# A change to a kernel

A Trainium2 kernel in raw Bass. Each change is traced through the code before it is run; then its result is given, and at the end why.

## The inputs

The reference program's inputs, by name, type and shape:

~~~text
L0_attn_x: float32 [4, 1024, 256]
L0_attn_Wq: float32 [256, 256]
L0_attn_Wk: float32 [256, 256]
L0_attn_Wv: float32 [256, 256]
L0_attn_Wo: float32 [256, 256]
L0_attn_quadrant_weights: float32 [4]
L0_ffn_fast_b: float32 [16, 16]
L0_ffn_w_fc: float32 [1024, 256]
L0_ffn_w_proj: float32 [256, 1024]
L0_ffn_u: float32 [1024, 16]
L0_ffn_v: float32 [16, 256]
L0_ffn_gate: float32 []
L1_attn_A: float32 [256, 16, 16]
L1_attn_Bm: float32 [256, 16]
L1_attn_Cm: float32 [256, 16]
L1_attn_Dm: float32 [256]
L1_attn_ln_w: float32 [256]
L1_attn_ln_b: float32 [256]
L1_attn_W_out: float32 [256, 256]
L1_attn_b_out: float32 [256]
L1_ffn_Wg: float32 [256, 16]
L1_ffn_bg: float32 [16]
L1_ffn_bias: float32 [16]
L1_ffn_W1: float32 [16, 256, 512]
L1_ffn_b1: float32 [16, 512]
L1_ffn_W2: float32 [16, 512, 256]
L1_ffn_b2: float32 [16, 256]
~~~

## The kernel

This version passes the check below. Parts that the changes do not touch are left out, as marked.

~~~python
from contextlib import ExitStack
import concourse.bass as bass
from concourse import mybir
F32 = mybir.dt.float32
BF16 = mybir.dt.bfloat16
F32R = mybir.dt.float32r
I32 = mybir.dt.int32
U32 = mybir.dt.uint32
ALU = mybir.AluOpType
ACT = mybir.ActivationFunctionType
AX = mybir.AxisListType.X
ds = bass.ds
P = 128
BATCH, SEQ, D = 4, 1024, 256
T = BATCH * SEQ
NT = T // P
DK = D // P
CT = 4
CW = CT * P
NC = T // CW
BANK = 512
EPS = 1e-5
H, HD = 16, 16
HH = HD // 2
HG = 4
# ... lines 26 to 35 left out
RING = 3
E = 16
EH = 512
EK = EH // P
MT = (2 * T + E * (P - 1)) // P
class ChunkNorm:
    def __init__(self, nc, sem, sbuf, stack, name, src):
        self.nc, self.src = nc, src
# ... lines 44 to 76 left out
def chunks(eng, body, first=False):
# ... lines 78 to 90 left out
class Count:
    def __init__(self, sem):
        self.sem, self.n = sem, 0
    def mark(self, ins):
        ins.then_inc(self.sem, 1)
        self.n += 1
    def wait(self, eng):
        eng.wait_ge(self.sem, self.n)
def transformer_kernel(nc, ins, out, stop="end"):
# ... lines 100 to 105 left out
    out_tiles = out_rows.rearrange("(t p) d -> p t d", p=P)
# ... lines 107 to 109 left out
    def sem(name):
        phase_sems.append(nc.alloc_semaphore(name))
        return phase_sems[-1]
# ... lines 113 to 115 left out
            def _(pool):
                nc.clear_and_free_semaphores(phase_sems)
        phase_sems.clear()
    def sbuf(stack, name, shape, dt=F32):
        return stack.enter_context(nc.sbuf_tensor(name, shape, dt))
    with outer:
        ps = outer.enter_context(nc.psum_tensor("ps", [P, 8, BANK], F32))
        X = sbuf(outer, "X", [P, NT, D])
        ident = sbuf(outer, "ident", [P, P])
        identb = sbuf(outer, "identb", [P, P], BF16)
        pqk = nc.dram_tensor("qk_parts", [2, PARTS, DK, P, T], BF16, kind="Internal").ap()
        mid = ExitStack()
        with mid:
            ffw = FeedForwardWeights(sbuf, mid)
            with ExitStack() as st:
# ... lines 131 to 133 left out
                def load_qk(sp, u, r):
                    b, g = u // UPB, u % UPB
                    for side, pairs in ((1, PAIR_Q), (0, PAIR_K)):
                        for j, part in enumerate(pairs):
                            src = pqk.rearrange("s a k p t -> s a (k p) t").rearrange("s a (g h c) t -> s a g c h t", h=HG, c=HD)
                            sp.dma_start(KQ[r][j * HD:(j + 1) * HD, side],
                                         src[1 - side, part, ds(g, 1), :, :, ds(SEQ * b, SEQ)].rearrange("g c h t -> (g c) h t")).then_inc(kq_loaded[r], 16)
                with ExitStack() as s1:
# ... lines 142 to 162 left out
                    stored = [sem(f"parts_stored{h}") for h in range(2)]
                    with nc.Block() as block:
# ... lines 165 to 172 left out
                            def body(c, h):
                                if isinstance(c, int) and c == NC - 2:
                                    for h2 in range(2):
                                        sp.wait_ge(stored[h2], 16 * (NC // 2))
                                    for u in range(2):
                                        load_qk(sp, u, u)
                                sp.wait_ge(lo_ready, 2 * DK * (c + 2))
                                sp.sem_inc(parts_turn, 1)
                                sp.dma_start(pqk[:, :, :, :, ds(CW * c, CW)].rearrange("s a k p n -> p (s a k) n"),
                                             parts[:, h].rearrange("p s a k n -> p (s a k) n")).then_inc(stored[h], 16)
# ... lines 183 to 186 left out
                        def _(pool):
# ... lines 188 to 190 left out
                            for m in (ident, identb):
                                nc.gpsimd.affine_select(out=m[:], in_=m[:], compare_op=ALU.not_equal, fill=1.0, base=0,
                                                        pattern=[[-1, P]], channel_multiplier=1).then_inc(id_ready, 1)
# ... lines 194 to 201 left out
                            def body(c, h):
                                if more(c, 2):
                                    norm.root(pool, c + 2, h)
                                for m in range(2 * DK):
                                    pool.wait_ge(mid_ready, 2 * DK * c + m + 1)
                                    nc.gpsimd.tensor_tensor(part(h, m, 2), rest[:, m], part(h, m, 1), op=ALU.subtract).then_inc(lo_ready, 1)
                            chunks(pool, body)
                        @block.vector
                        def _(dve):
# ... lines 211 to 215 left out
                            steps = Count(quad_steps)
# ... lines 217 to 249 left out
                            def body(c, h):
                                if more(c, 1):
                                    norm.apply(dve, c + 1, 1 - h, lambda k: xn[:, 1 - h, k])
                                if more(c, 2):
                                    stats(c + 2, h)
                                for m in range(2 * DK):
                                    dve.wait_ge(hi_ready, 2 * DK * c + m + 1)
                                    dve.wait_ge(lo_ready, 2 * DK * c + m + 1)
                                    nc.vector.tensor_tensor(rest[:, m], ps[:, 2 + m], part(h, m, 0), op=ALU.subtract).then_inc(rest_ready, 1)
                                if more(c, 1):
                                    low(c + 1, 1 - h)
# ... lines 261 to 330 left out
                        def _(sp):
                            sp.dma_start(out_tiles, tiles).then_inc(done, 16)
                            sp.wait_ge(done, 16)
# ... lines 334 to 348 left out
class FeedForwardWeights:
# ... lines 350 to 364 left out
        self.f_loaded, self.p_loaded, self.small_loaded, self.mags, self.steps = (
            sem(n) for n in ("wf_loaded", "wp_loaded", "lowrank_loaded", "ffn_mags", "ffn_steps"))
# ... lines 367 to 370 left out
        for dst, src in ((self.u, u), (self.fb, fb), (self.v, v), (self.gate, gate.partition_broadcast(P)), (self.wo, wo)):
# ... lines 372 to 379 left out
    def quantise(self, nc, pool, above):
        sc, steps = self.sc, Count(self.steps)
        def step(ins):
            steps.mark(ins)
            steps.wait(pool)
# ... lines 385 to 414 left out
            def _(pool):
                with pool.Fori(0, NC // 2) as i:
                    for h in range(2):
                        c = 2 * i + h
                        pool.wait_ge(at_tr, c + 1)
                        nc.gpsimd.tensor_copy(flat(stage[:, h]), flat(ATT[:, ds(CT * c, CT), :])).then_inc(staged, 1)
# ... lines 421 to 428 left out
                def body(c, h):
                    act.wait_ge(at_tr, c + 3)
                    nc.scalar.copy(flat(aT[0][:, h]), two(0)).then_inc(ah_ready, 1)
# ... lines 432 to 455 left out
                def body(c, h):
                    if more(c, 1):
                        low(c + 1, 1 - h)
                    dve.wait_ge(o_done, c + 1)
                    chunk = flat(X[:, ds(CT * c, CT), :])
                    nc.vector.tensor_tensor(chunk, two(2 + 2 * h), chunk, op=ALU.add).then_inc(o_added, 1)
# ... lines 462 to 518 left out
def feed_forward(nc, sem, sbuf, ps, X, ident, ffw):
    wfT, wpT, pscale = ffw.wfT, ffw.wpT, ffw.pscale
    with ExitStack() as st:
        with ExitStack() as s1:
# ... lines 523 to 534 left out
            with nc.Block() as block:
                @block.gpsimd
                def _(pool):
# ... lines 538 to 541 left out
                    def add(c):
# ... lines 543 to 545 left out
                    def body(c, h):
                        if not (isinstance(c, int) and c < 2):
                            add(c - 2)
                        if more(c, 2):
                            norm.root(pool, c + 2, h)
# ... lines 551 to 603 left out
                    def body(c, h):
                        for m in range(FK):
                            act.wait_ge(h_done, FK * c + m + 1)
                            act.wait_ge(s_ready, FK * c + m + 1)
                            nc.scalar.activation(relu[:, m % 2], ps[:, 2 + m % HB], ACT.Relu).then_inc(relu_ready, 1)
                            if m > 0:
                                sq_high(c, h, m - 1)
                        sq_high(c, h, FK - 1)
                        if more(c, 1):
                            high(c + 1, 1 - h)
# ... lines 614 to 624 left out
                    def body(c, h):
                        pe.wait_ge(xl_ready, c + 1)
                        for m in range(FK):
                            pe.wait_ge(relu_ready, FK * c + m + 1)
                            todo = [p for dk in range(DK) for p in split_products([w[:, dk, m * P:(m + 1) * P] for w in wfT], [x[:, h, dk] for x in xT])]
                            for j, (w, x) in enumerate(todo):
                                last = nc.tensor.matmul(ps[:, 2 + m % HB], w, x, start=(j == 0), stop=(j == len(todo) - 1))
                            last.then_inc(h_done, 1)
                        if more(c, 1):
                            turn(c + 1, 1 - h)
                        if not is_first(c):
                            outputs(c - 1, 1 - h)
# ... lines 637 to 647 left out
N = 16
GC = P // N
NG = D // GC
SLOT = 4
# ... lines 652 to 656 left out
def ssm(nc, sem, sbuf, ps, X, ident, a_in, bm_in, cm_in, dm_in, lnw_in, lnb_in, wout_in, bout_in, by_k):
    zline = nc.dram_tensor("toeplitz_lines", [D, 2 * P], F32, kind="Internal").ap()
    NB = NG // SLOT
    HS = SLOT // 2
    W = GC * NT
    with ExitStack() as st:
# ... lines 663 to 666 left out
        with ExitStack() as s0:
# ... lines 668 to 698 left out
            x_steps, hmz, xs_ready, g_done, g_steps, T_done, T_kept, ks_done, hs_ready, hm_ready, y_done, y_kept = (
# ... lines 700 to 704 left out
            stored = [sem(f"z_stored{z}") for z in range(2)]
            loaded = [[sem(f"t_loaded{z}{j}") for j in range(SLOT)] for z in range(2)]
# ... lines 707 to 727 left out
            with nc.Block() as block:
# ... lines 729 to 762 left out
                def _(pool):
# ... lines 764 to 770 left out
                    nc.gpsimd.affine_select(out=mask[:], in_=mask[:], compare_op=ALU.is_ge, fill=0.0, base=0,
                                            pattern=[[-N, GC]], channel_multiplier=1).then_inc(mz, 1)
                    pool.wait_ge(mz, 2)
                    nc.gpsimd.affine_select(out=mask[:], in_=mask[:], compare_op=ALU.is_ge, fill=0.0, base=N - 1,
                                            pattern=[[N, GC]], channel_multiplier=-1).then_inc(mask_ready, 1)
                    pool.wait_ge(t_steps, 1)
                    nc.gpsimd.affine_select(out=turned[:], in_=turned[:], compare_op=ALU.not_equal, fill=1.0, base=1 - P,
                                            pattern=[[1, P]], channel_multiplier=1).then_inc(t_steps, 1)
# ... lines 779 to 781 left out
                    def body(made, used):
# ... lines 783 to 797 left out
                        tiles = ds(NT // NB * b, NT // NB)
# ... lines 799 to 801 left out
                def _(dve):
# ... lines 803 to 830 left out
                    def keep_level(b, z, l):
                        m = 1 << l
                        for h in range(2):
                            if l <= LEVELS:
                                dve.wait_ge(lv[h], LV * b + l + 2)
                                src, dst = pair(0, h), of_pair(W1, h)
# ... lines 837 to 849 left out
                    def beside_first(l):
                        if l < NC:
                            norm.stats(dve, l, l % 2)
                        if 0 < l <= NC:
                            tiles = slice(CT * (l - 1), CT * l)
# ... lines 855 to 884 left out
                    def body(made, used):
                        if made is not None:
                            build(made[0])
                        for l in range(LEVELS + 2):
                            if made is not None:
                                keep_level(*made, l)
                            if used is not None:
                                recur(used[0], l)
                            else:
                                beside_first(l)
                    batches(dve, body)
                @block.scalar
                def _(act):
# ... lines 898 to 904 left out
                    def keep_level(b, z, l):
                        m = 1 << l
                        for h in range(2):
                            act.wait_ge(lv[h], LV * b + l + 2)
                            src, dst = pair(1, h), of_pair(W2, h)
# ... lines 910 to 927 left out
                    def body(made, used):
                        if made is not None:
                            b = made[0]
                            for h in range(2):
                                act.wait_ge(lv[h], LV * b + 1)
                                nc.scalar.copy(of_pair(W2, h)[:, :, P:2 * P], pair(1, h)[:, :, 0:P]).then_inc(w2r[h], 1)
                        for l in range(LEVELS + 2):
                            if made is not None:
                                keep_level(*made, l)
                            if used is not None:
                                recur(used[0], l)
                    batches(act, body)
                @block.tensor
                def _(pe):
# ... lines 942 to 964 left out
                    def recur(b, z, l):
# ... lines 966 to 975 left out
                        elif 2 + NS <= l < 4 + NS:
                            p = l - 2 - NS
                            if p == 0:
                                pe.wait_ge(y_kept, 2 * b + 2)
                            for j in slots(p):
                                pe.wait_ge(loaded[z][j], 16 * (b // 2) + 16)
# ... lines 982 to 1038 left out
        ssm_output(nc, sem, sbuf, ps, X, Y, ident, woT, lnwb, turned)
def toeplitz(line):
    a = line.rearrange("a c n -> (a c) n")
    return bass.AP(tensor=a.tensor, offset=a.offset, ap=[[1, P], *a.ap])
def ssm_output(nc, sem, sbuf, ps, X, Y, ident, woT, lnwb, turned):
    with ExitStack() as st:
        yn = sbuf(st, "yn", [P, 2, CT, D])
        gT = sbuf(st, "gT", [P, 2, DK, CW])
        norm = ChunkNorm(nc, sem, sbuf, st, "lny", Y)
        n_tr, g_ready, o_done, o_added = (sem("so_" + n) for n in ("n_tr", "g_ready", "done", "added"))
        with nc.Block() as block:
            @block.gpsimd
            def _(pool):
                norm.start(pool)
                for c in range(2):
                    norm.root(pool, c, c)
                def body(c, h):
                    if more(c, 2):
                        norm.root(pool, c + 2, h)
                chunks(pool, body)
            @block.vector
            def _(dve):
                dve.sem_inc(o_added, 2)
# ... lines 1062 to 1064 left out
                def body(c, h):
                    if more(c, 2):
                        norm.stats(dve, c + 2, h)
                    if more(c, 1):
                        if not is_first(c):
                            dve.wait_ge(n_tr, c)
                        norm.apply(dve, c + 1, 1 - h, lambda k: yn[:, 1 - h, k])
                    if not is_first(c):
                        add(c - 1, 1 - h)
                def add(c, h):
                    dve.wait_ge(o_done, c + 1)
                    chunk = X[:, ds(CT * c, CT), :].rearrange("p k d -> p (k d)")
                    nc.vector.tensor_tensor(chunk, ps[:, 4 + 2 * h:6 + 2 * h].rearrange("p a n -> p (a n)"), chunk, op=ALU.add).then_inc(o_added, 1)
# ... lines 1078 to 1080 left out
            def _(act):
                def body(c, h):
                    act.wait_ge(n_tr, c + 1)
                    act.wait_ge(o_added, c + 1)
                    for dk in range(DK):
                        nc.scalar.activation(gT[:, h, dk], ps[:, 2 * h + dk], ACT.Gelu, bias=lnwb[:, 1, dk:dk + 1], scale=lnwb[:, 0, dk:dk + 1]).then_inc(g_ready, 1)
                chunks(act, body)
            @block.tensor
            def _(pe):
# ... lines 1090 to 1097 left out
                def body(c, h):
                    if more(c, 1):
                        turn(c + 1, 1 - h)
                    pe.wait_ge(g_ready, DK * (c + 1))
                    pe.wait_ge(o_added, c + 1)
                    for k in range(CT):
                        for dk in range(DK):
                            last = nc.tensor.matmul(ps[:, 4 + 2 * h + k // 2, (k % 2) * D:(k % 2 + 1) * D], gT[:, h, dk, k * P:(k + 1) * P], woT[:, dk],
                                                    start=(dk == 0 and k % 2 == 0), stop=(dk == DK - 1), skip_group_check=True)
                    last.then_inc(o_done, 1)
# ... lines 1108 to 1122 stand in the diff
            xT = sbuf(s0, "e_xT", [P, 2, DK, CW])
            wg = sbuf(s0, "wg", [P, DK, E])
            bgb = sbuf(s0, "bgb", [P, 2, E])
            b1r = sbuf(s0, "b1r", [E * EK, P])
            L, hot1, hot2, tmp, C = (sbuf(s0, "r_" + n, [P, NT, E]) for n in ("logits", "hot1", "hot2", "tmp", "sums"))
# ... lines 1128 to 1137 stand in the diff
            in_lane = sbuf(s0, "r_in_lane", [P, 2, PLACES, P], BF16)
            in_tile = sbuf(s0, "r_in_tile", [P, 2, PLACES, 2, MT], BF16)
            is_tile = sbuf(s0, "r_is_tile", [P, 2, PLACES, MT], BF16)
            tab = sbuf(s0, "r_tab", [P, MT])
            held = xT[:].rearrange("p h k n -> p (h k n)")[:, 0:MT * E].rearrange("p (m e) -> p m e", e=E)
            ended = sbuf(s0, "r_ended", [P, MT])
            ne = sbuf(s0, "r_ne", [P, 4, E])
            ni = sbuf(s0, "r_ni", [P, 2, E], I32)
            ei, ti = sbuf(s0, "r_ei", [P, E], I32), sbuf(s0, "r_ti", [P, MT], I32)
# ... lines 1147 to 1149 left out
            norm = ChunkNorm(nc, sem, sbuf, s0, "ln4", X)
            small, x_tr, xT_ready, lg_done, b1_tr, b1_kept, r_steps, r_exp, c_ready, c_done, iotas = (
                sem("r_" + n) for n in ("small_loaded", "x_tr", "xT_ready", "logits_done", "b1_tr", "b1_kept", "steps", "exp", "consts", "counted", "iotas"))
            hot_ready, gap_ready, one_hot, with_part, with_tile, summed = (sem("r_" + n) for n in ("hot_ready", "gap_ready", "one_hot", "with_part", "with_tile", "summed"))
            stored = [sem(f"r_stored{h}") for h in range(2)]
# ... lines 1155 to 1157 left out
            with nc.Block() as block:
                @block.sync
                def _(sp):
# ... lines 1161 to 1164 left out
                    for h in range(2):
                        sp.sem_inc(stored[h], 16)
                    for c in range(NC):
                        sp.wait_ge(norm.ready, c + 1)
                        sp.dma_start(xrows[CW * c:CW * (c + 1)].rearrange("(k p) d -> p k d", p=P), xc[:, c % 2]).then_inc(stored[c % 2], 16)
# ... lines 1170 to 1173 left out
                    for h in range(2):
                        sp.wait_ge(stored[h], 16 * (NC // 2 + 1))
                @block.gpsimd
                def _(pool):
                    nc.gpsimd.memset(ones[:], 1.0).then_inc(c_ready, 1)
                    pool.wait_ge(c_ready, 1)
                    nc.gpsimd.affine_select(out=before[:], in_=ones[:], compare_op=ALU.is_ge, fill=0.0, base=-1,
                                            pattern=[[1, P]], channel_multiplier=-1).then_inc(c_ready, 1)
                    nc.gpsimd.iota(ei[:], pattern=[[1, E]], base=-E, channel_multiplier=0).then_inc(iotas, 1)
# ... lines 1183 to 1189 stand in the diff
                    def body(c, h):
                        if more(c, 2):
                            norm.root(pool, c + 2, h)
# ... lines 1193 to 1199 stand in the diff
                def _(dve):
                    norm.stats(dve, 0, 0)
                    norm.stats(dve, 1, 1)
                    norm.apply(dve, 0, 0, lambda k: xc[:, 0, k])
                    def body(c, h):
                        if more(c, 2):
                            norm.stats(dve, c + 2, h)
                        if more(c, 1):
                            dve.wait_ge(x_tr, c + 1)
                            dve.wait_ge(stored[1 - h], 16 * ((c + 1) // 2) + 16)
                            norm.apply(dve, c + 1, 1 - h, lambda k: xc[:, 1 - h, k])
                    chunks(dve, body)
                    dve.wait_ge(b1_tr, 1)
                    nc.vector.tensor_copy(b1T[:], ps[:, 7, 0:E * EK]).then_inc(b1_kept, 1)
                    steps = Count(r_steps)
                    def step(ins):
                        steps.mark(ins)
                        steps.wait(dve)
# ... lines 1218 to 1225 stand in the diff
                    dve.wait_ge(lg_done, NC)
                    step(nc.vector.tensor_tensor(L[:], ps[:, 4].rearrange("p (t e) -> p t e", e=E), of_e(bgb[:, 0]), op=ALU.add))
                    step(nc.vector.tensor_tensor(L[:], L[:], of_e(bgb[:, 1]), op=ALU.add))
                    for s, hot in enumerate((hot1, hot2)):
                        step(nc.vector.reduce_max(top[:, s], L[:], AX))
                        step(nc.vector.tensor_tensor(tmp[:], L[:], of_t(top[:, s]), op=ALU.is_equal))
                        step(nc.vector.tensor_tensor(tmp[:], tmp[:], of_e(ef[:]), op=ALU.mult))
                        step(nc.vector.tensor_reduce(at[:, s], tmp[:], AX, ALU.min))
                        step(nc.vector.tensor_tensor(hot[:], of_t(at[:, s]), of_e(ef[:]), op=ALU.is_equal))
                        if s == 0:
                            step(nc.vector.scalar_tensor_tensor(L[:], hot[:], -3e38, L[:], op0=ALU.mult, op1=ALU.add))
                    nc.vector.tensor_tensor(chosen[:], hot1[:], hot2[:], op=ALU.add).then_inc(hot_ready, 1)
# ... lines 1238 to 1252 left out
                    while d < E:
                        steps.mark(nc.vector.tensor_tensor(ne[:, y, d:E], ne[:, x, d:E], ne[:, x, 0:E - d], op=ALU.add))
# ... lines 1255 to 1259 left out
                    step(nc.vector.tensor_tensor(S[:], a[:], tot, op=ALU.subtract))
                    step(nc.vector.tensor_tensor(S[:], S[:], pre, op=ALU.add))
                    step(nc.vector.tensor_tensor(S[:], S[:], of_e(ne[:, 3]), op=ALU.add))
# ... lines 1263 to 1269 stand in the diff
                    step(nc.vector.tensor_copy(at2[:], split[:]))
                    def rows(n, s, i):
                        dve.wait_ge(summed, n + 1)
                        some = slice(i, i + PLACES)
                        nc.vector.tensor_tensor(is_tile[:, s], tile_no[:].unsqueeze(1).broadcast_to([P, PLACES, MT]),
                                                at2[:, 0, s, some].unsqueeze(2).broadcast_to([P, PLACES, MT]), op=ALU.is_equal).then_inc(one_hot, 1)
                        nc.vector.tensor_tensor(in_lane[:, s], lane[:].unsqueeze(1).broadcast_to([P, PLACES, P]),
                                                at2[:, 1, s, some].unsqueeze(2).broadcast_to([P, PLACES, P]), op=ALU.is_equal).then_inc(one_hot, 1)
                    places(rows)
                    step(nc.vector.tensor_tensor(held, ne[:, x].unsqueeze(1).broadcast_to([P, MT, E]), tf[:].unsqueeze(2).broadcast_to([P, MT, E]), op=ALU.is_le))
# ... lines 1280 to 1282 left out
                    step(nc.vector.tensor_scalar(ex[:, 2], ex[:, 1], 1.0, None, ALU.add))
                    step(nc.vector.reciprocal(weight[:, 0], ex[:, 2]))
                    step(nc.vector.tensor_tensor(weight[:, 1], ex[:, 1], weight[:, 0], op=ALU.mult))
# ... lines 1286 to 1292 stand in the diff
                        act.wait_ge(x_tr, c + 2)
                        nc.scalar.copy(xT[:, h].rearrange("p k n -> p (k n)"), ps[:, 2 * h:2 * h + 2].rearrange("p a n -> p (a n)")).then_inc(xT_ready, 1)
                    chunks(act, body)
                    act.wait_ge(gap_ready, 1)
                    nc.scalar.activation(ex[:, 1], ex[:, 0], ACT.Exp).then_inc(r_exp, 1)
                    def parts(n, s, i):
                        act.wait_ge(one_hot, 2 * n + 1)
                        nc.scalar.activation(in_tile[:, s, :, 0], is_tile[:, s], ACT.Copy, scale=part_no[:]).then_inc(with_part, 1)
                    places(parts)
                @block.tensor
                def _(pe):
                    pe.wait_ge(small, 64)
                    nc.tensor.transpose(ps[:, 7, 0:E * EK], b1r[:], ident[0:E * EK, 0:E * EK]).then_inc(b1_tr, 1)
                    pe.sem_inc(x_tr, 1)
# ... lines 1307 to 1313 left out
                    def body(c, h):
                        if more(c, 1):
                            turn(c + 1, 1 - h)
                        pe.wait_ge(xT_ready, c + 1)
                        for k in range(CT):
                            for dk in range(DK):
                                last = nc.tensor.matmul(ps[:, 4, ds(E * (CT * c + k), E)], xT[:, h, dk, k * P:(k + 1) * P], wg[:, dk],
                                                        start=(dk == 0), stop=(dk == DK - 1), skip_group_check=True)
                        last.then_inc(lg_done, 1)
# ... lines 1323 to 1328 left out
                    pe.sem_inc(summed, 2)
                    def add(n, s, i):
# ... lines 1331 to 1333 left out
                        for j in range(PLACES):
                            last = nc.tensor.matmul(ps[:, 0, 0:2 * MT], in_lane[:, s, j], in_tile[:, s, j].rearrange("p a m -> p (a m)"),
                                                    start=(n == 0 and j == 0), stop=(n == 2 * NT // PLACES - 1 and j == PLACES - 1))
                        last.then_inc(summed, 1)
                    places(add)
        with ExitStack() as s1:
            AHEAD = 4
            xin = sbuf(s1, "e_xin", [P, AHEAD, D])
            xT = sbuf(s1, "e_xinT", [P, 2, DK, P])
            w1 = sbuf(s1, "e_w1", [P, 2, DK, EH])
            hT = sbuf(s1, "e_hiddenT", [P, 2, EK, P])
# ... lines 1345 to 1379 stand in the diff
                    def fetch(k, r):
                        pool.wait_ge(xt_done, k + 1)
                        pool.sem_inc(fetch_turn, 1)
                        nc.gpsimd.tensor_copy(index[:, r:r + 1], token[:, ds(k, 1)]).then_inc(index_ready, 1)
# ... lines 1384 to 1390 stand in the diff
                        z = r % 2
                        act.wait_ge(xt_done, k + AHEAD + 1)
                        nc.scalar.copy(xT[:, z].rearrange("p k n -> p (k n)"), ps[:, XT_BANK[z], 0:D]).then_inc(xt_kept, 1)
                        if not is_first(k):
                            half(k - 1, 1 - z)
                        if not (isinstance(k, int) and k == MT - 1):
                            first_weights(k + 1, 1 - z)
                    def first_weights(k, z):
                        e = of_tile(act, k)
                        nc.scalar.copy(w1[:, z].rearrange("p k h -> p (k h)"), W1[:, ds(e, 1)].rearrange("p a k h -> p (a k h)")).then_inc(w1_kept, 1)
                    def half(k, z):
                        e = of_tile(act, k)
                        act.wait_ge(ht_done, k + 1)
                        for j in range(HK):
                            nc.scalar.activation(hT[:, z, j], ps[:, HA_BANK[z], j * P:(j + 1) * P], ACT.Relu, bias=b1T[:, ds(EK * e + j, 1)]).then_inc(hta_kept, 1)
                    act.wait_ge(w_loaded[0], 16 * NC)
                    first_weights(0, 0)
                    tiles(act, body)
                    half(MT - 1, (MT - 1) % 2)
                @block.vector
                def _(dve):
                    def outputs(k, r):
# ... lines 1413 to 1419 stand in the diff
                        e = of_tile(dve, k)
                        dve.wait_ge(ht_done, k + 1)
                        for j in range(HK, EK):
                            nc.vector.tensor_scalar(hT[:, z, j], ps[:, HB_BANK[z], (j - HK) * P:(j - HK + 1) * P], b1T[:, ds(EK * e + j, 1)], 0.0, ALU.add, ALU.max).then_inc(htb_kept, 1)
                        if is_first(k):
                            dve.wait_ge(b2_loaded, 16)
                        else:
                            outputs(k - 1, r - 1)
# ... lines 1428 to 1430 left out
                def _(pe):
                    def turn_x(k, r):
                        z = r % 2
                        pe.wait_ge(x_loaded[r], 16 * (k // AHEAD) + 16)
                        for dk in range(DK):
                            last = nc.tensor.transpose(ps[:, XT_BANK[z], dk * P:(dk + 1) * P], xin[:, r, dk * P:(dk + 1) * P], ident[:])
                        last.then_inc(xt_done, 1)
                    def second(k, z):
                        e = of_tile(pe, k)
                        pe.wait_ge(y_kept, k + 1)
                        pe.wait_ge(hta_kept, HK * (k + 1))
                        pe.wait_ge(htb_kept, HK * (k + 1))
                        for j in range(EK):
                            last = nc.tensor.matmul(ps[:, Y_BANK[z], 0:D], hT[:, z, j], W2[:, ds(e, 1), j, :].rearrange("p a d -> p (a d)"), start=(j == 0), stop=(j == EK - 1))
                        last.then_inc(m2_done, 1)
                    def body(k, r):
                        z = r % 2
                        pe.wait_ge(w1_kept, k + 1)
                        pe.wait_ge(xt_kept, k + 1)
# ... lines 1450 to 1454 left out
                        last.then_inc(ht_done, 1)
                        if not (isinstance(k, int) and k == MT - 1):
                            turn_x(k + 1, (r + 1) % AHEAD)
                        if not is_first(k):
                            second(k - 1, 1 - z)
                    pe.sem_inc(y_kept, 2)
                    pe.wait_ge(w_loaded[1], 16 * NC)
                    turn_x(0, 0)
# ... lines 1463 to 1507 stand in the diff
    PR = sbuf(stack, "PR", [P, 2, HG, SEQ])
    VO = sbuf(stack, "VO", [P, KT, HG, 2 * HD])
    OT = sbuf(stack, "OT", [P, SEQ])
# ... lines 1511 to 1519 left out
    row_loaded = [sem(f"row_loaded{r}") for r in range(RING)]
# ... lines 1521 to 1525 left out
    order = [(h, q, k) for h in range(HG) for q in range(QT) for k in range(QC)]
# ... lines 1527 to 1532 left out
    place = {event: e for e, event in enumerate(events)}
# ... lines 1534 to 1546 left out
    with nc.Block() as block:
        @block.vector
        def _(dve):
# ... lines 1550 to 1569 left out
            def heads_out(u, r):
                for k in range(2):
# ... lines 1572 to 1576 left out
                    nc.vector.tensor_tensor(
                        V[:, ds(QT * b + QT // 2 * k, QT // 2), ds(HG * HD * g, HG * HD)].rearrange("p q (h c) -> p q h c", h=HG),
                        o[:, :, :, 0:HD], rec[:, k].unsqueeze(3).broadcast_to([P, QT // 2, HG, HD]), op=ALU.mult).then_inc(att_steps, 1)
# ... lines 1580 to 1625 left out
        def _(pool):
            nc.gpsimd.memset(KQ[RING - 1][KROWS:AROWS, 0].rearrange("p h n -> p (h n)"), 1.0).then_inc(ones_ready, 1)
            pool.wait_ge(ones_ready, 1)
            pool.wait_ge(ready, 1)
            def unit(at):
# ... lines 1631 to 1633 left out
                pool.sem_inc(vo_turn, 1)
# ... lines 1635 to 1661 left out
        def _(pe):
            def bank_read(u, e):
                while True:
# ... lines 1665 to 1667 left out
                    kind, t = events[e]
# ... lines 1669 to 1767 left out
~~~

## The check

Each version is built for the chip and then run in the instruction-level simulator with its race detector on. The run must end, and the outputs must be finite and agree with the reference within bounds. A version can fail by a data race, a semaphore race, a deadlock, NaN or inf, wrong values, a read of memory that it has not written, or a refusal by the build. The simulator fills memory that was never written with NaN and refuses most reads of bytes that still belong to an earlier tile.

## Change 1, to the kernel above

~~~diff
--- before.py
+++ after.py
@@ -1108,15 +1108,15 @@
                 chunks(pe, body)
 def moe(nc, sem, sbuf, ps, X, ident, out_tiles, wg_in, bg_in, bias_in, w1_in, b1_in, w2_in, b2_in):
     xrows = nc.dram_tensor("expert_inputs", [T, D], F32, kind="Internal").ap()
-    ysort = nc.dram_tensor("outputs_by_expert", [MT * P, D], F32, kind="Internal").ap()
+    y_rows = nc.dram_tensor("expert_outputs", [(1 + 2) * T, D], F32, kind="Internal").ap()
     with ExitStack() as st:
         W1 = sbuf(st, "eW1", [P, E, DK, EH])
         W2 = sbuf(st, "eW2", [P, E, EK, D])
         b1T = sbuf(st, "b1T", [P, E * EK])
-        slot = sbuf(st, "slot", [P, 2, NT], U32)
         weight = sbuf(st, "weight", [P, 2, NT])
         owner = sbuf(st, "owner", [P, MT], I32)
-        token = sbuf(st, "token", [P, MT], U32)
+        token = sbuf(st, "token", [P, MT], I32)
+        y_row = sbuf(st, "y_row", [P, MT], I32)
         w_loaded = [sem(f"e_w_loaded{q}") for q in range(2)]
         with ExitStack() as s0:
             xc = sbuf(s0, "e_xn", [P, 2, CT, D])
@@ -1128,10 +1128,10 @@
             top, at = (sbuf(s0, "r_" + n, [P, 2, NT]) for n in ("top", "at"))
             ex = sbuf(s0, "r_exp", [P, 3, NT])
             PLACES = 8
-            ai, pi, ci = (sbuf(s0, "r_" + n, [P, w], I32) for n, w in (("ai", P), ("pi", 1), ("ci", NT)))
+            ai, pi, ci = (sbuf(s0, "r_" + n, [P, w], I32) for n, w in (("ai", P), ("pi", 1), ("ci", 2 * NT)))
             lane = sbuf(s0, "r_lane", [P, P], BF16)
             tile_no = sbuf(s0, "r_tile_no", [P, MT], BF16)
-            part_no, token_tile = sbuf(s0, "r_part_no", [P, 1]), sbuf(s0, "r_token_tile", [P, NT], BF16)
+            part_no, row_tile = sbuf(s0, "r_part_no", [P, 1]), sbuf(s0, "r_row_tile", [P, 2, NT], BF16)
             place = sbuf(s0, "r_place", [P, 2, NT], I32)
             split = sbuf(s0, "r_split", [P, 2, 2, NT], I32)
             at2 = sbuf(s0, "r_at2", [P, 2, 2, NT], BF16)
@@ -1183,7 +1183,7 @@
                     nc.gpsimd.iota(ti[:], pattern=[[1, MT]], base=0, channel_multiplier=0).then_inc(iotas, 1)
                     nc.gpsimd.iota(ai[:], pattern=[[1, P]], base=0, channel_multiplier=0).then_inc(iotas, 1)
                     nc.gpsimd.iota(pi[:], pattern=[[1, 1]], base=0, channel_multiplier=1).then_inc(iotas, 1)
-                    nc.gpsimd.iota(ci[:], pattern=[[1, NT]], base=0, channel_multiplier=0).then_inc(iotas, 1)
+                    nc.gpsimd.iota(ci[:], pattern=[[1, 2 * NT]], base=NT, channel_multiplier=0).then_inc(iotas, 1)
                     norm.start(pool)
                     for c in range(2):
                         norm.root(pool, c, c)
@@ -1193,7 +1193,7 @@
                     chunks(pool, body)
                     def tiles(n, s, i):
                         pool.wait_ge(one_hot, 2 * n + 1)
-                        nc.gpsimd.tensor_tensor(in_tile[:, s, :, 1], is_tile[:, s], token_tile[:, i:i + PLACES].unsqueeze(2).broadcast_to([P, PLACES, MT]),
+                        nc.gpsimd.tensor_tensor(in_tile[:, s, :, 1], is_tile[:, s], row_tile[:, s, i:i + PLACES].unsqueeze(2).broadcast_to([P, PLACES, MT]),
                                                 op=ALU.mult).then_inc(with_tile, 1)
                     places(tiles)
                 @block.vector
@@ -1218,8 +1218,9 @@
                     of_e = lambda v: v.unsqueeze(1).broadcast_to([P, NT, E])
                     of_t = lambda v: v.unsqueeze(2).broadcast_to([P, NT, E])
                     dve.wait_ge(iotas, 5)
-                    for dst, src in ((lane, ai), (tile_no, ti), (part_no, pi), (token_tile, ci)):
+                    for dst, src in ((lane, ai), (tile_no, ti), (part_no, pi)):
                         steps.mark(nc.vector.tensor_copy(dst[:], src[:]))
+                    steps.mark(nc.vector.tensor_copy(row_tile[:].rearrange("p s t -> p (s t)"), ci[:]))
                     steps.mark(nc.vector.tensor_copy(ef[:], ei[:]))
                     step(nc.vector.tensor_copy(tf[:], ti[:]))
                     dve.wait_ge(small, 64)
@@ -1263,7 +1264,6 @@
                     for s, hot in enumerate((hot1, hot2)):
                         step(nc.vector.tensor_tensor(tmp[:], hot[:], S[:], op=ALU.mult))
                         step(nc.vector.reduce_sum(at[:, s], tmp[:], AX))
-                    steps.mark(nc.vector.tensor_copy(slot[:], at[:]))
                     step(nc.vector.tensor_copy(place[:], at[:]))
                     steps.mark(nc.vector.tensor_scalar(split[:, 0], place[:], P.bit_length() - 1, None, ALU.arith_shift_right))
                     step(nc.vector.tensor_scalar(split[:, 1], place[:], P - 1, None, ALU.bitwise_and))
@@ -1286,7 +1286,8 @@
                     dve.wait_ge(summed, 2 + 2 * NT // PLACES)
                     step(nc.vector.tensor_copy(tab[:], ps[:, 0, 0:MT]))
                     step(nc.vector.scalar_tensor_tensor(tab[:], ps[:, 0, MT:2 * MT], float(P), tab[:], op0=ALU.mult, op1=ALU.add))
-                    step(nc.vector.tensor_copy(token[:], tab[:]))
+                    step(nc.vector.tensor_copy(y_row[:], tab[:]))
+                    step(nc.vector.tensor_scalar(token[:], y_row[:], T - 1, None, ALU.bitwise_and))
                 @block.scalar
                 def _(act):
                     def body(c, h):
@@ -1345,35 +1346,30 @@
             y = sbuf(s1, "e_y", [P, 2, D])
             b2b = sbuf(s1, "b2b", [P, E, D])
             index = sbuf(s1, "e_index", [P, AHEAD], U32)
-            index_ready, fetch_turn = sem("e_index_ready"), sem("e_x_turn")
+            y_index = sbuf(s1, "e_y_index", [P, 2], U32)
+            index_ready, y_index_ready, fetch_turn = sem("e_index_ready"), sem("e_y_index_ready"), sem("e_x_turn")
             x_loaded = [sem(f"e_x_loaded{r}") for r in range(AHEAD)]
             stored = [sem(f"e_y_stored{z}") for z in range(2)]
-            b2_loaded, w1_kept, xt_done, xt_kept, ht_done, hta_kept, htb_kept, m2_done, y_kept, y_turn = (
-                sem("e_" + n) for n in ("b2_loaded", "w1_kept", "xt_done", "xt_kept", "ht_done", "hta_kept", "htb_kept", "m2_done", "y_kept", "y_turn"))
+            b2_loaded, w1_kept, xt_done, xt_kept, ht_done, hta_kept, htb_kept, m2_done, y_kept = (
+                sem("e_" + n) for n in ("b2_loaded", "w1_kept", "xt_done", "xt_kept", "ht_done", "hta_kept", "htb_kept", "m2_done", "y_kept"))
             assert AHEAD % 2 == 0
+            FIRST = AHEAD + 1
             XT_BANK, HA_BANK, HB_BANK, Y_BANK = (0, 7), (1, 2), (3, 4), (5, 6)
             HK = EK // 2
             of_tile = lambda eng, k: eng.value_load(owner[0:1, ds(k, 1)] if not isinstance(k, int) else owner[0:1, k:k + 1], min_val=0, max_val=E - 1)
             def tiles(eng, body):
-                body(0, 0)
-                with eng.Fori(0, (MT - 1) // AHEAD) as i:
-                    for r in range(1, AHEAD + 1):
+                turns = (MT - 1 - FIRST) // AHEAD
+                for k in range(FIRST):
+                    body(k, k % AHEAD)
+                with eng.Fori(0, turns) as i:
+                    for r in range(FIRST, FIRST + AHEAD):
                         body(AHEAD * i + r, r % AHEAD)
-                for k in range((MT - 1) // AHEAD * AHEAD + 1, MT):
+                for k in range(FIRST + turns * AHEAD, MT):
                     body(k, k % AHEAD)
             with nc.Block() as block:
                 @block.sync
                 def _(sp):
-                    def store(k, r):
-                        sp.wait_ge(y_kept, k + 3)
-                        sp.sem_inc(y_turn, 1)
-                        sp.dma_start(ysort[ds(P * k, P), :], y[:, r % 2]).then_inc(stored[r % 2], 16)
                     sp.dma_start(b2b[:], b2_in.partition_broadcast(P)).then_inc(b2_loaded, 16)
-                    for z in range(2):
-                        sp.sem_inc(stored[z], 16)
-                    tiles(sp, store)
-                    for z in range(2):
-                        sp.wait_ge(stored[z], 16 * ((MT - z + 1) // 2 + 1))
                 @block.gpsimd
                 def _(pool):
                     pool.sem_inc(xt_done, AHEAD)
@@ -1384,7 +1380,22 @@
                         pool.wait_ge(index_ready, k + 1)
                         pool.sem_inc(fetch_turn, 1)
                         nc.gpsimd.indirect_dma_start(xin[:, r], None, xrows, bass.IndirectOffsetOnAxis(ap=index[:, r:r + 1], axis=0)).then_inc(x_loaded[r], 16)
-                    tiles(pool, fetch)
+                    def scatter(k, z):
+                        pool.wait_ge(y_kept, k + 3)
+                        pool.sem_inc(fetch_turn, 1)
+                        nc.gpsimd.tensor_copy(y_index[:, z:z + 1], y_row[:, ds(k, 1)]).then_inc(y_index_ready, 1)
+                        pool.wait_ge(y_index_ready, k + 1)
+                        pool.sem_inc(fetch_turn, 1)
+                        nc.gpsimd.indirect_dma_start(y_rows, bass.IndirectOffsetOnAxis(ap=y_index[:, z:z + 1], axis=0), y[:, z], None).then_inc(stored[z], 16)
+                    def body(k, r):
+                        fetch(k, r)
+                        if not isinstance(k, int) or k >= FIRST:
+                            scatter(k - FIRST, (r + 1) % 2)
+                    tiles(pool, body)
+                    for k in range(MT - FIRST, MT):
+                        scatter(k, k % 2)
+                    for z in range(2):
+                        pool.wait_ge(stored[z], 16 * ((MT - z + 1) // 2))
                 @block.scalar
                 def _(act):
                     def body(k, r):
@@ -1413,7 +1424,8 @@
                         z = r % 2
                         e = of_tile(dve, k)
                         dve.wait_ge(m2_done, k + 1)
-                        dve.wait_ge(stored[z], 16 * (k // 2) + 16)
+                        if not isinstance(k, int) or k >= 2:
+                            dve.wait_ge(stored[z], 16 * (k // 2))
                         nc.vector.tensor_tensor(y[:, z], ps[:, Y_BANK[z], 0:D], b2b[:, ds(e, 1), :].rearrange("p a d -> p (a d)"), op=ALU.add).then_inc(y_kept, 1)
                     def body(k, r):
                         z = r % 2
@@ -1463,45 +1475,46 @@
                     tiles(pe, body)
                     second(MT - 1, (MT - 1) % 2)
         with ExitStack() as s2:
-            RING = 4
-            got = sbuf(s2, "e_got", [P, RING, 2, D])
-            place = sbuf(s2, "e_place", [P, 2, 2, RING], U32)
-            place_ready, fetch_turn = sem("e_place_ready"), sem("e_fetch_turn")
-            fetched = [sem(f"e_fetched{r}") for r in range(RING)]
-            added, out_turn, out_stored = sem("e_added"), sem("out_turn"), sem("out_stored")
+            LOADED = 4
+            got = sbuf(s2, "e_got", [P, LOADED, 2, CT, D])
+            w = sbuf(s2, "e_weight", [P, 2, 2, CT])
+            loaded = [sem(f"e_y_loaded{r}") for r in range(LOADED)]
+            load_turn, w_ready, added, out_turn, out_stored = (sem(n) for n in ("e_load_turn", "e_w_ready", "e_added", "out_turn", "out_stored"))
             with nc.Block() as block:
-                @block.gpsimd
-                def _(pool):
-                    pool.sem_inc(added, 2 * RING)
-                    with pool.Fori(0, NT // RING // 2) as i2:
-                        for h in range(2):
-                            i = 2 * i2 + h
-                            pool.wait_ge(added, 2 * RING * i + 2)
-                            nc.gpsimd.tensor_copy(place[:, h], slot[:, :, ds(RING * i, RING)]).then_inc(place_ready, 1)
-                            pool.wait_ge(place_ready, i + 1)
-                            for r in range(RING):
-                                pool.wait_ge(added, 2 * (RING * i + r) + 2)
-                                pool.sem_inc(fetch_turn, 1)
-                                for s in range(2):
-                                    nc.gpsimd.indirect_dma_start(got[:, r, s], None, ysort, bass.IndirectOffsetOnAxis(ap=place[:, h, s, r:r + 1], axis=0)).then_inc(fetched[r], 16)
+                @block.sync
+                def _(sp):
+                    sp.sem_inc(added, 2 * CT * LOADED)
+                    with sp.Fori(0, NC // LOADED) as i:
+                        for r in range(LOADED):
+                            c = LOADED * i + r
+                            sp.wait_ge(added, 2 * CT * (c + 1))
+                            for s in range(2):
+                                sp.sem_inc(load_turn, 1)
+                                sp.dma_start(got[:, r, s], y_rows[ds((1 + s) * T + CW * c, CW), :].rearrange("(k p) d -> p k d", p=P)).then_inc(loaded[r], 16)
                 @block.vector
                 def _(dve):
-                    with dve.Fori(0, NT // RING) as i:
-                        for r in range(RING):
-                            t = RING * i + r
-                            dve.wait_ge(fetched[r], 32 * i + 32)
-                            row = X[:, ds(t, 1), :].rearrange("p a d -> p (a d)")
+                    with dve.Fori(0, NC // LOADED) as i:
+                        for r in range(LOADED):
+                            c = LOADED * i + r
+                            n = 2 * CT * (c + LOADED)
+                            dve.wait_ge(added, n)
+                            dve.sem_inc(load_turn, 1)
+                            nc.vector.tensor_copy(w[:, r % 2], weight[:, :, ds(CT * c, CT)]).then_inc(w_ready, 1)
+                            dve.wait_ge(w_ready, c + 1)
+                            dve.wait_ge(loaded[r], 32 * i + 32)
                             for s in range(2):
-                                nc.vector.scalar_tensor_tensor(row, got[:, r, s], weight[:, s, ds(t, 1)], row, op0=ALU.mult, op1=ALU.add).then_inc(added, 1)
+                                for k in range(CT):
+                                    row = X[:, ds(CT * c + k, 1), :].rearrange("p a d -> p (a d)")
+                                    nc.vector.scalar_tensor_tensor(row, got[:, r, s, k], w[:, r % 2, s, k:k + 1], row, op0=ALU.mult, op1=ALU.add).then_inc(added, 1)
                                 if s == 0:
-                                    dve.wait_ge(added, 2 * t + 2 * RING + 1)
-                @block.sync
-                def _(sp):
-                    with sp.Fori(0, NT // RING) as i:
-                        sp.wait_ge(added, 2 * RING * (i + 2))
-                        sp.sem_inc(out_turn, 1)
-                        sp.dma_start(out_tiles[:, ds(RING * i, RING), :], X[:, ds(RING * i, RING), :]).then_inc(out_stored, 16)
-                    sp.wait_ge(out_stored, 16 * (NT // RING))
+                                    dve.wait_ge(added, n + CT)
+                @block.scalar
+                def _(act):
+                    with act.Fori(0, NC) as c:
+                        act.wait_ge(added, 2 * CT * (c + 1 + LOADED))
+                        act.sem_inc(out_turn, 1)
+                        act.dma_start(out_tiles[:, ds(CT * c, CT), :], X[:, ds(CT * c, CT), :]).then_inc(out_stored, 16)
+                    act.wait_ge(out_stored, 16 * NC)
 def attention(nc, sem, stack, sbuf, ps, ident, identb, KQ, kq_loaded, load_qk, V, ffw):
     KQ.append(sbuf(stack, f"KQ{RING - 1}", [P, 2, HG, SEQ], BF16))
     kept = sbuf(stack, "ffn_above", [P, FH])
~~~

### Trace

1. The hunks, in order.
- `ysort` and `slot` go; DRAM `y_rows` [3T, D] and SBUF `y_row` (I32) come; `token` becomes I32.
- `ci` widens to 2·NT with `base=NT`; `row_tile` [P, 2, NT] replaces `token_tile` in the Pool multiply.
- `y_row` takes `tab`; `token` is `y_row & (T - 1)`.
- `y_index`, `y_index_ready` and `FIRST = 5` are added; `tiles` peels five trips.
- SP's `store` and the preload of `stored` go; Pool gains `scatter`, an indirect DMA from `y[:, z]` into `y_rows`.
- DVE's `stored[z]` threshold becomes `16 * (k // 2)` for k ≥ 2.
- The last block loads `got` [P, 4, 2, CT, D] by plain DMA, copies `w`, and stores from ACT.

2. Row numbers. T = 4096, NT = 32, NC = 8, MT = (8192 + 2032) // 128 = 79. `ci` holds 32..95, all exact in bf16, so `row_tile[:, s, t]` = 32 + 32s + t. `tab` = 128·(32 + 32s + t) + p = (1 + s)·T + token. The mask 4095 returns the token. The maximum is 12287, inside 3T rows. `ci` is written by the fifth iota, covered by `dve.wait_ge(iotas, 5)`. Pool reads `row_tile` after `one_hot`, raised by DVE instructions that follow `step` waits on that copy. `token` is read after the block ends. The bitwise op is I32 to I32, the form already used for `split[:, 1]`. The Pool copies I32 to U32 carry values below 2^24. The final load `y_rows[ds((1 + s) * T + CW * c, CW)]` reads rows T..3T−1, each named once, since every token has two choices. No unwritten row is read.

3. Padding slots. There are 79·128 = 10112 slots and 8192 choices, so 1920 slots match no one-hot column and get `tab` = 0, `y_row` = 0, `token` = 0. Each such slot is scattered to `y_rows` row 0. Row 0 is never read, so values are safe. Within one DMA the index 0 repeats; the Trainium skill, "DMA: Bandwidth & Descriptors", states that indices of a scatter must be unique in one DMA and that one duplicate lands. That harms only the unused row. Padding also spreads over many tiles (up to one partial tile per expert plus trailing empty tiles), so the order between scatters must be traced separately, in step 6.

4. `tiles` coverage and deadlock. turns = (79 − 1 − 5) // 4 = 18. Peeled: k = 0..4. Loop: k = 4i + 5..8, i.e. 5..76. Tail: k = 77, 78. Slot `r % AHEAD` equals k % 4. In the loop `(r + 1) % 2` for k = 5 (r = 1) is 0, matching tile 0; for k = 8 (r = 0) it is 1, matching tile 3. Pool trip k waits `xt_done ≥ k + 1` (4 preloaded, so turn_x(k − 4)), then `y_kept ≥ k − 2`, meaning outputs(k − 5). DVE issues outputs(k − 5) in body(k − 4), needing `ht_done` of tile k − 4, second(k − 5), which PE issues in body(k − 4) after turn_x(k − 3), needing fetch(k − 3), already issued. It also needs scatter(k − 7), issued in Pool trip k − 2. Every dependence points to an earlier Pool trip, so no cycle appears. Final waits: z = 0 gives 16·40, z = 1 gives 16·39, matching 40 even and 39 odd tiles.

5. `y` and `y_index` reuse. outputs(k) overwrites `y[:, z]` after `stored[z] ≥ 16·(k // 2)`: k = 2 needs 16, scatter(0); k = 78 needs 624, scatter(76). scatter(k) itself follows outputs(k), which passed that threshold, so one DMA per `stored[z]` is in flight. The rewrite of `y_index[:, z]` in scatter(k) follows `y_kept ≥ k + 3`, hence outputs(k), hence completion of scatter(k − 2), its last reader. The DMA reads the index after `y_index_ready ≥ k + 1`. Both buffers are closed by those lines.

6. Are consecutive scatters ordered? scatter(k) waits only on `y_kept ≥ k + 3` and `y_index_ready`. Through outputs(k) it follows scatter(k − 2), on the same `stored[z]`. scatter(k − 1) signals `stored[1 − z]`, first awaited in outputs(k + 1), which comes later. No line makes scatter(k) wait for scatter(k − 1). The Trainium skill, "DMA: Bandwidth & Descriptors", states that two DMAs through the same queue are not ordered and that only the completion semaphore orders them. So two adjacent tiles that both hold padding write `y_rows` row 0 unordered. Does that occur? Used tiles number the sum of ⌈count/128⌉ over 16 experts, about 64 + 8 = 72 for counts near 512, and 79 only if nearly every count is one above a multiple of 128. So about seven trailing tiles are wholly empty, and the last partial tile precedes them. For example, scatter(77) and scatter(78) both write row 0, with all 128 partitions, issued back to back in `for k in range(MT - FIRST, MT)`. That is a write-after-write on DRAM that nothing orders. The earlier version stored tile k to its own rows `ds(P * k, P)`, so this overlap is new.

7. A coarser view of the destination. The AP given is the whole of `y_rows`. If the detector takes the whole tensor as written, scatter(0) and scatter(1) already conflict; if it takes the indexed rows, the padding tiles do. How it treats indirect destinations, the Trainium skill does not say. A separate dump region of T rows suggests the author expected row 0 to be harmless, but no wait supports that.

8. Last block. `added` is preloaded with 32. SP for chunk c waits 8(c + 1): c = 0..3 pass at once; c = 4 needs 40, chunk 0's eight adds done, freeing slot 0; c = 7 needs 64. DVE waits n = 8(c + 4): 32 at c = 0, 88 at c = 7, so all earlier readers of `w` are finished. `loaded[r] ≥ 32i + 32` counts both DMAs of the slot. `added ≥ n + CT` orders s = 1 after s = 0 on the same rows. ACT waits 8(c + 5): 40 at c = 0, 96 at c = 7, the final total 32 + 64. These counts agree. SP's first threshold of 8 is met by its own preload alone.

9. Space. Per partition: W1 64 KiB... corrected: W1 is 16·2·512·4 = 65536 B, W2 is 16·4·256·4 = 65536 B, X is 32768 B, `got` is 4·2·4·256·4 = 32768 B. The sum is 196608 B plus about 2 KiB of small tensors, near 194 KiB, under the roughly 208 KiB usable. Allocations in the omitted lines are not counted. Growth in `s0` and `s1` is a few hundred bytes.

10. Weighing. Values, counts and liveness hold. The one fault found is the unordered pair of adjacent scatters writing `y_rows` row 0, present on every schedule once two neighbouring tiles carry padding, which the trailing empty tiles make near certain. It cannot corrupt the output, so it would surface only as a race report. The forecast is a data race on DRAM; a pass follows if the detector does not track indirect destinations, and a refusal of repeated indices is a smaller possibility.

Verdict before the run: it fails with a data race (chance of passing: 40 in 100).

### Result

The version failed with a data race.

~~~text
RaceCondition: Single-core race (core 0)
WRITE(expert_outputs) without proper synchronization with prior op WRITE(expert_outputs) that updates e_y_stored0 to 576, but this WRITE only waited on e_y_stored0 >= 560 since its last clear or decrement (10 increments before that are not counted). Both are SDMA packets (numbered per (queue, engine) ring, over the whole run, in the order their producers registered them): prior is packets on SWDGE queue 0 (qPoolDynamic) engines 5,6,7,8,9,10,11,12,13,14,15 (#154 on engine 0); current is packets on SWDGE queue 0 (qPoolDynamic) engines 0,1,2,3,4,5,6,7,8,9,10,11,12,13,14,15 (#156 on engine 0): the [cut]
Prior Instruction I-23326 :  PL DMACopy out=[dt.float32@expert_outputs_set:[[256, 12288], [1, 256]]] in=[dt.float32@e_y_set:[[512, 128], [1, 256]], dt.uint32@e_y_index_set:[[2, 128], [1, 1]], R[Pool_last_index_23324]] queue=qPoolDynamic mode=Copy oob_is_err=True cce_op=AluOpType.bypass single_packet=False ant_dge_precooked=False  update:S[e_y_stored0]+=16
Current Instruction I-23374 :  PL DMACopy out=[dt.float32@expert_outputs_set:[[256, 12288], [1, 256]]] in=[dt.float32@e_y_set+256:[[512, 128], [1, 256]], dt.uint32@e_y_index_set+1:[[2, 128], [1, 1]], R[Pool_last_index_23372]] queue=qPoolDynamic mode=Copy oob_is_err=True cce_op=AluOpType.bypass single_packet=False ant_dge_precooked=False  update:S[e_y_stored1]+=16
~~~

## Trying a fix

Step 6 found it. `e_y_stored0` reaching 576 marks scatter(70); 560 is scatter(68), awaited by outputs(70). The `e_y_stored1` DMA is therefore likely scatter(71). The message is cut after the packet lists. Scatter needs the previous tile's completion, whichever `z` carried it.

~~~diff
--- before.py
+++ after.py
@@ -1386,4 +1386,5 @@
                         nc.gpsimd.tensor_copy(y_index[:, z:z + 1], y_row[:, ds(k, 1)]).then_inc(y_index_ready, 1)
                         pool.wait_ge(y_index_ready, k + 1)
+                        pool.wait_ge(stored[1 - z], 16 * ((k + 1) // 2))
                         pool.sem_inc(fetch_turn, 1)
                         nc.gpsimd.indirect_dma_start(y_rows, bass.IndirectOffsetOnAxis(ap=y_index[:, z:z + 1], axis=0), y[:, z], None).then_inc(stored[z], 16)
~~~

Before scatter(k), (k + 1) // 2 scatters have used `stored[1 - z]`: 0 for k = 0, 36 for k = 71, giving 576. Each was issued earlier by Pool, so no cycle arises, and the next increment of that semaphore follows the wait. Row 0 still repeats inside one DMA; earlier partial tiles ran without a report of that. The last block has not yet run, but its counts hold in step 8. Chance of passing: 88 in 100.

The patched version passed the check.

The pass confirms that the wait on `stored[1 - z]` ends the report, and the check found no other fault, in the last block either. The second DMA of the message is scatter(71): every later scatter on `stored[1]` follows outputs(72), which waits for 576. It cures the race with more order than needed: adjacent scatters cannot overlap even where their tiles hold no padding. Row 0 still repeats inside one DMA; distinct padding rows below T, where `y_row` is made, would end both. The patched version was not run on a chip.

## Why change 1 failed

Two scatters in flight must name different rows, or the later must be ordered after the earlier one's completion, in this kernel by a wait for its completion semaphore, the ordering that step 6 cites. Here nothing made scatter(71) wait for scatter(70). The message does not print the row, but each row from T up is named by one slot only, so the row that both wrote is row 0, the row of the padding slots. Before the change each tile was stored to its own rows, `ds(P * k, P)`. Row 0 is not read by the final load, so the code indicates that only the checker objects; not run on a chip.

The trace in hindsight. Step 6 decided it, with step 3's padding count. One false phrase, step 6: "79 only if nearly every count is one above a multiple of 128"; 79 tiles need 1920 padding slots, 120 per expert, so counts average 8 above a multiple. The reported pair comes earlier than the example 77 and 78. On step 7: scatter(0) and scatter(1) raised nothing, so the detector follows indexed rows. The patched version keeps the repeated indices that step 3 noted, and neither the build nor the run refused them. Step 6's tile count was a guess about the data; step 9 left unprinted allocations uncounted.

To carry over. When a store to fixed rows becomes an indexed scatter, work out which index the padding slots receive, and check whether two scatters in flight can name the same destination row.
